# A change to a kernel

A Trainium2 kernel in raw Bass. Each change is traced through the code before it is run; then its result is given, and at the end why.

## The inputs

The reference program's inputs, by name, type and shape:

~~~text
x: float32 [16, 56, 512]
ctx_4096: float32 [16, 1500, 512]
L0_xattn_Wq: float32 [512, 512]
L0_xattn_bq: float32 [512]
L0_xattn_Wk: float32 [512, 512]
L0_xattn_bk: float32 [512]
L0_ffn_gate_w: float32 [16, 512]
L0_ffn_bias: float32 [16]
L0_ffn_Wg: float32 [16, 256, 512]
L0_ffn_Wu: float32 [16, 256, 512]
L0_ffn_Wd: float32 [16, 512, 256]
L0_ffn_Sg: float32 [256, 512]
L0_ffn_Su: float32 [256, 512]
L0_ffn_Sd: float32 [512, 256]
~~~

## The kernel

This version passes the check below. Parts that the changes do not touch are left out, as marked.

~~~python
import concourse.bass as bass
from concourse import mybir
from contextlib import ExitStack
import numpy as np
BATCH, TEXT, DIM = 16, 56, 512
CTX = 1500
EXPERTS, INNER, TOPK = 16, 256, 4
P = 128
KD = DIM // P
KI = INNER // P
PAIRS = BATCH // 2
HALF = P // 2
PAIR_TOKENS = 2 * TEXT
TOKENS = BATCH * TEXT
ROW_TILE = 125
ROW_TILES = CTX // ROW_TILE
GROUPS = 3
PER_GROUP = ROW_TILES // GROUPS
CHUNKS = 3
CHUNK = CTX // CHUNKS
SPRAY = 112
SCALE = float(DIM) ** -0.5
EPS = 1e-5
REGION = 1024
TILES_MAX = -(-TOKENS // P)
DUMP = EXPERTS * REGION
SLOTS = 4
HELD = 4
AHEAD = 5
RING = 16
WFREE = KD * 2 * INNER + KI * DIM
UP, DOWN = KD * 2 * INNER, KI * DIM
PIECES = KD + KI
FIRST, SECOND, THIRD = (range(i * PIECES // 3, (i + 1) * PIECES // 3) for i in range(3))
C_ID, C_TRI, C_IOTA, C_REGION = 0, P, 2 * P, 2 * P + EXPERTS
C_VALID = C_REGION + EXPERTS
C_DUMP = C_VALID + 1
C_STEP = C_DUMP + TOPK
C_TOK = C_STEP + 1
C_THR = C_TOK + 1
C_ALL = C_THR + TILES_MAX
class Chain:
    def __init__(self, eng, sem):
        self.eng, self.sem, self.base, self.n = eng, sem, 0, 0
    def mark(self, ins):
        ins.then_inc(self.sem, 1)
        self.n += 1
    def link(self, ins):
        self.mark(ins)
        self.eng.wait_ge(self.sem, self.base + self.n)
    def body(self, start, i, per):
        self.base, self.n = start + i * per, 0
    def now(self):
        return self.base + self.n
def moe_attention_kernel(nc, x, ctx, ctx_t, wq, bq, wk, bk, gate_t, gate_b, experts, shared,
# ... lines 56 to 59 left out
    ALU, ACT, AX = mybir.AluOpType, mybir.ActivationFunctionType, mybir.AxisListType
    h_rows = nc.dram_tensor("h_rows", [TOKENS + P, DIM], fp32, kind="Internal").ap()
    entries = nc.dram_tensor("entries", [DUMP + PAIRS * TOPK * P, 2], i32, kind="Internal").ap()
    x_v = x.rearrange("(r b) t d -> b t r d", b=2)
    ctx_flat = ctx.rearrange("b t d -> (b t) d")
    es = ExitStack()
    with es:
        def sb(name, shape, dt=fp32):
            return es.enter_context(nc.sbuf_tensor(name, shape, dt))
        def sem(name):
            return es.enter_context(nc.semaphore(name))
        def before(name, shape, later):
            with nc.sbuf_tensor(name, shape, fp32) as first:
                pass
            left = int(np.prod(shape[1:]))
            seconds = []
            for part, n, dt in later:
                seconds.append(sb(part, [P, n], dt))
                left -= n
            assert left >= 0
            if left:
                sb(f"{name}_rest", [P, left])
            return first, seconds
# ... lines 83 to 85 left out
        ctx_rows, split_parts = before("ctx_rows", [P, GROUPS, 2, PER_GROUP * DIM], (
            ("up_hi0", UP, f32r), ("up_lo0", UP, f32r), ("up_hi1", UP, f32r), ("up_lo1", UP, f32r),
            ("down_hi0", DOWN, f32r), ("down_lo0", DOWN, f32r), ("down_hi1", DOWN, f32r), ("down_lo1", DOWN, f32r)))
        with nc.sbuf_tensor("h_t", [P, PAIRS * KD * P], fp32) as h_t:
            pass
        w_qk, (slot3, down_hi3) = before("w_qk", [P, 2 * KD * DIM], (("slot3", WFREE, fp32), ("down_hi3", DOWN, f32r)))
        down_lo3 = sb("down_lo3", [P, DOWN], f32r)
        xs = sb("xs", [P, PAIRS, DIM])
        w_fold = sb("w_fold", [P, KD, DIM])
        fold_cols = sb("fold_cols", [P, 2 * KD + 1])
        shared_sb = sb("shared_sb", [P, WFREE])
        gate_sb = sb("gate_sb", [P, KD, EXPERTS])
        gate_bias = sb("gate_bias", [P, EXPERTS])
        bq_sb = sb("bq_sb", [P, KD])
        bk_sb = sb("bk_sb", [P, KD])
        cst = sb("cst", [P, C_ALL])
# ... lines 102 to 105 left out
        xn = sb("xn", [P, DIM])
        xn_t = sb("xn_t", [P, KD, P])
        g_t = sb("g_t", [P, KD, P])
        probs, (half_tanh, gated_rows, z_rows, zt_hi_cols, zt_lo_cols) = before("probs", [P, CTX], (
            ("half_tanh", INNER, fp32), ("gated_rows", INNER, fp32), ("z_rows", INNER, fp32),
            ("zt_hi", KI * P, f32r), ("zt_lo", KI * P, f32r)))
        zt_hi, zt_lo = (v[:, :].rearrange("p (k n) -> p k n", k=KI) for v in (zt_hi_cols, zt_lo_cols))
        probs_t, (y_sb,) = before("probs_t", [P, ROW_TILES * P], (("y_sb", 2 * DIM, fp32),))
# ... lines 114 to 126 left out
        row_sum = sb("row_sum", [P, 1])
        row_inv = sb("row_inv", [P, 1])
        c_sb = sb("c_sb", [P, 1])
        g_exp = sb("g_exp", [P, EXPERTS])
        g_exp1 = sb("g_exp1", [P, EXPERTS])
        g_sig = sb("g_sig", [P, EXPERTS])
        g_score = sb("g_score", [P, EXPERTS])
# ... lines 134 to 155 left out
        turn = sb("turn", [1, EXPERTS, EXPERTS])
# ... lines 157 to 168 left out
        ident = cst[:, C_ID:C_ID + P]
# ... lines 170 to 172 left out
        scores = es.enter_context(nc.psum_tensor("scores", [P, CHUNKS, 512], fp32))
        b3, b4, b5, b6, b7 = (es.enter_context(nc.psum_tensor(n, [P, 512], fp32))
                              for n in ("b3", "b4", "b5", "b6", "b7"))
        x_loaded, c_loaded = sem("x_loaded"), sem("c_loaded")
        wq_loaded, wk_loaded, sh_loaded = sem("wq_loaded"), sem("wk_loaded"), sem("sh_loaded")
        shared_loaded = sem("shared_loaded")
        cols_loaded = [sem(f"cols_loaded{k}") for k in range(KD)]
        rows_loaded = [sem(f"rows_loaded{g}") for g in range(GROUPS)]
        cols_used, rows_used = sem("cols_used"), sem("rows_used")
        init_ready, init_stored = sem("init_ready"), sem("init_stored")
        var_ready, rstd_ready, xn_ready = sem("var_ready"), sem("rstd_ready"), sem("xn_ready")
        xt_ready, xnt_ready = sem("xt_ready"), sem("xnt_ready")
        fold_ready, folded, g_ready, gt_ready, c_read = (sem("fold_ready"), sem("folded"), sem("g_ready"),
                                                         sem("gt_ready"), sem("c_read"))
        scores_ready, bias_ready, probs_ready = sem("scores_ready"), sem("bias_ready"), sem("probs_ready")
        pt_ready, ptt_ready, attended_ready = sem("pt_ready"), sem("ptt_ready"), sem("attended_ready")
        x1_ready, h_ready, ht_ready, htt_ready = sem("x1_ready"), sem("h_ready"), sem("ht_ready"), sem("htt_ready")
        gate_ready, gexp_ready, mask_ready = sem("gate_ready"), sem("gexp_ready"), sem("mask_ready")
# ... lines 191 to 208 left out
        block = es.enter_context(nc.Block())
        def settle(eng):
            eng.sem_inc(waited, 1)
        def pair_of(turn):
            return (turn + PAIRS - 1) % PAIRS
        def h_t_of(turn):
            return h_t[:, bass.ds(turn * (KD * P), KD * P)].rearrange("p (k n) -> p k n", k=KD)
        up_banks = ((b6, b7), (b5, scores[:, 1, :]))
        y_bank = scores[:, 2, :]
        wq_sb = w_qk[:, 0:KD * DIM].rearrange("p (k n) -> p k n", k=KD)
        wk_sb = w_qk[:, KD * DIM:].rearrange("p (k n) -> p k n", k=KD)
        class Turns:
            def __init__(self, eng, name):
                self.eng = eng
                self.tile, self.now, self.next = (eng.alloc_register(f"{name}_{r}") for r in ("tile", "now", "next"))
                eng.reg_mov(self.tile, 0)
                eng.reg_mov(self.now, self.load(0))
                eng.reg_mov(self.next, self.load(1))
            def load(self, turn):
                return self.eng.value_load(plan[0:1, bass.ds(turn, 1)], min_val=0, max_val=TILES_MAX)
            def count(self, reg):
                return self.eng.snap(reg, min_val=0, max_val=TILES_MAX)
            def t(self, first=0):
                return self.eng.snap(self.tile, min_val=first, max_val=EXPERTS * TILES_MAX)
# ... lines 233 to 235 left out
        def piece(s, i):
            if i < KD:
                at = slice(i * 2 * INNER, (i + 1) * 2 * INNER)
                return expert_w[s][:, at], [part[:, at] for part in up_parts[s % 2]]
            at = slice((i - KD) * DIM, (i - KD + 1) * DIM)
            return expert_w[s][:, UP + at.start:UP + at.stop], [part[:, at] for part in down_parts[s]]
        @block.sync
        def _(sp):
            for i in range(2):
                sp.sem_inc(entry_loaded[i], 16)
            sp.dma_start(cst[:], consts).then_inc(c_loaded, 16)
            sp.dma_start(wq_sb, wq).then_inc(wq_loaded, 16)
            sp.dma_start(wk_sb, wk).then_inc(wk_loaded, 16)
            sp.dma_start(bq_sb[:], bq).then_inc(wq_loaded, 16)
            sp.dma_start(bk_sb[:], bk).then_inc(wk_loaded, 16)
            for b in range(2):
                sp.dma_start(xs[HALF * b:HALF * b + TEXT, 0:1, :], x_v[b][:, PAIRS - 1:PAIRS, :]).then_inc(x_loaded, 16)
                sp.dma_start(xs[HALF * b:HALF * b + TEXT, 1:PAIRS, :], x_v[b][:, 0:PAIRS - 1, :]).then_inc(x_loaded, 16)
            for b in range(2):
                sp.dma_start(xs[HALF * b + TEXT:HALF * (b + 1), :, :], entry_init[1]).then_inc(x_loaded, 16)
            def load_cols(r, k):
                sp.dma_start(ctx_cols[:, k * 2 * CTX:(k + 1) * 2 * CTX],
                             ctx_t[bass.ds(r, 1), k, :, :].rearrange("a p n -> (a p) n")).then_inc(cols_loaded[k], 16)
            def rows_of(r, b, g, parts):
                at = ctx_flat[bass.ds(r * (2 * CTX) + b * CTX, parts * ROW_TILES), :]
                return at.rearrange("(p g c) d -> g p (c d)", g=GROUPS, c=PER_GROUP)[g]
            def load_rows(r, g, last=False):
                for b in range(2):
                    if last and b == 1:
                        rows = rows_of(r, b, g, ROW_TILE)
                        for part in (slice(0, SPRAY), slice(SPRAY, ROW_TILE)):
                            sp.dma_start(ctx_rows[part, g, b, :], rows[part]).then_inc(rows_loaded[g], 16)
                    else:
                        sp.dma_start(ctx_rows[:, g, b, :], rows_of(r, b, g, P)).then_inc(rows_loaded[g], 16)
            first_pair = pair_of(0)
            for k in range(KD):
                load_cols(first_pair, k)
            for g in range(GROUPS):
                load_rows(first_pair, g, last=True)
            sp.dma_start(gate_sb[:], gate_t).then_inc(sh_loaded, 16)
            sp.dma_start(gate_bias[:], gate_b.to_broadcast([P, EXPERTS])).then_inc(sh_loaded, 16)
            sp.wait_ge(init_ready, 1)
            sp.dma_start(h_rows[TOKENS:TOKENS + P, :], zero_rows[:]).then_inc(init_stored, 16)
            with sp.Fori(0, PAIRS - 1) as r:
# ... lines 280 to 282 left out
                for g in range(GROUPS):
                    sp.wait_ge(rows_used, r * GROUPS + (g + 1))
                    load_rows(r, g)
            sp.dma_start(shared_sb[:], shared).then_inc(shared_loaded, 16)
            def load_weights(s, e):
                src = experts[e] if isinstance(e, int) else experts[bass.ds(e, 1), :, :].rearrange("a p n -> (a p) n")
                sp.dma_start(expert_w[s], src).then_inc(expert_loaded[s], 16)
                settle(sp)
            def load_entries(e, j):
# ... lines 292 to 296 left out
                for i in range(2):
                    with (sp.If(parity > 0) if i else sp.If(parity < 1)):
                        sp.wait_ge(entry_loaded[i], sp.snap((tv // 2 + 1) * 16))
                        settle(sp)
                        sp.dma_start(ring[:, bass.ds(slot, 1), :].rearrange("p a c -> p (a c)"),
                                     entries[bass.ds(at, P), :]).then_inc(entry_loaded[i], 16)
                sp.reg_add(t, t, 1)
            sp.wait_ge(cols_used, KD * PAIRS)
# ... lines 305 to 341 left out
        def _(pool):
# ... lines 343 to 352 left out
            def power(i):
                pool.wait_ge(var_ready, i + 1)
                nc.gpsimd.tensor_tensor(rstd[:], var_eps[:], neg_half[:], ALU.pow).then_inc(rstd_ready, 1)
            def scatter(r):
                pool.wait_ge(entries_ready, r + 1)
                settle(pool)
                for k in range(TOPK):
                    nc.gpsimd.indirect_dma_start(
                        entries[:, :], bass.IndirectOffsetOnAxis(ap=place[:, r, k:k + 1], axis=0),
                        entry[:, r, k, :], None).then_inc(entries_stored, 16)
# ... lines 363 to 366 left out
                power(p * 2)
                power(p * 2 + 1)
            power(2 * PAIRS - 2)
            pool.wait_ge(rows_loaded[GROUPS - 1], PAIRS * 32 + 16)
            scatter(0)
            power(2 * PAIRS - 1)
            for r in range(1, PAIRS):
# ... lines 374 to 379 left out
            def gather(t):
                pool.wait_ge(entry_loaded[0], (t // 2 + 2) * 16)
                settle(pool)
                pool.wait_ge(entry_loaded[1], ((t + 1) // 2 + 1) * 16)
                nc.gpsimd.tensor_copy(take_at[:], ring[:, bass.ds(t % RING, 1), 0]).then_inc(pool_step, 1)
            def one_of(t, count, start):
                if isinstance(t, int):
# ... lines 387 to 407 left out
            def add(t):
                pool.wait_ge(added, (t + 2) * 16)
                settle(pool)
                one_of(t, 2, lambda i: nc.gpsimd.indirect_dma_start(
                    out[:, :], bass.IndirectOffsetOnAxis(ap=add_at[:, 0:1], axis=0), y_sb[:, i * DIM:(i + 1) * DIM], None,
                    compute_op=ALU.add).then_inc(added, 16))
            def add_index(t):
                nc.gpsimd.tensor_copy(add_at[:], ring[:, bass.ds(t % RING, 1), 0]).then_inc(entry_free, 1)
            def take(t):
                pool.wait_ge(gathered, t * 16)
                gather(t)
                pool.wait_ge(pool_step, t + 2)
                gather_start(t)
# ... lines 421 to 440 left out
        def _(pe):
            def transposes(bank, src):
                for k in range(KD):
                    last = nc.tensor.transpose(bank[:, k * P:(k + 1) * P], src[:, k * P:(k + 1) * P], ident)
                return last
            def x_transpose(p, bank):
                pe.wait_ge(xn_ready, p + 1)
                transposes(bank, xn).then_inc(xt_ready, 1)
            def fold():
                pe.wait_ge(wq_loaded, 32)
                pe.wait_ge(wk_loaded, 32)
                for m, bank in enumerate((scores[:, 0, :], scores[:, 1, :], scores[:, 2, :], b6[:, :])):
                    for k in range(KD):
                        last = nc.tensor.matmul(bank, wq_sb[:, k, m * P:(m + 1) * P], wk_sb[:, k, :],
                                                start=(k == 0), stop=(k == KD - 1))
                    last.then_inc(fold_ready, 1)
                for col in range(2 * KD):
                    w, vec = ((wk_sb, bq_sb), (wq_sb, bk_sb))[col // KD]
                    at = col % KD * P
                    for k in range(KD):
                        nc.tensor.matmul(b7[:, col:col + 1], w[:, k, at:at + P], vec[:, k:k + 1],
                                         start=(k == 0), stop=(k == KD - 1))
                for k in range(KD):
                    last = nc.tensor.matmul(b7[:, 2 * KD:2 * KD + 1], bq_sb[:, k:k + 1].to_broadcast([P, P]),
                                            bk_sb[:, k:k + 1], start=(k == 0), stop=(k == KD - 1))
                last.then_inc(fold_ready, 1)
            def project(p):
                pe.wait_ge(xnt_ready, p + 1)
                for m in range(KD):
                    for k in range(KD):
                        last = nc.tensor.matmul(b7[:, m * P:(m + 1) * P], w_fold[:, k, m * P:(m + 1) * P],
                                                xn_t[:, k, :], start=(k == 0), stop=(k == KD - 1))
                last.then_inc(g_ready, 1)
            def project_bias(p):
                for k in range(KD):
                    last = nc.tensor.matmul(b3[:, 32:33], xn_t[:, k, :], fold_cols[:, KD + k:KD + k + 1],
                                            start=(k == 0), stop=(k == KD - 1))
                last.then_inc(g_ready, 1)
            def score(p):
                pe.wait_ge(gt_ready, p + 1)
                pe.wait_ge(probs_ready, p)
                for k in range(KD):
                    pe.wait_ge(cols_loaded[k], (p + 1) * 16)
                    for n in range(CHUNKS):
                        for b in range(2):
                            at = (2 * k + b) * CTX + n * CHUNK
                            last = nc.tensor.matmul(scores[HALF * b:HALF * (b + 1), n, 0:CHUNK],
                                                    g_t[:, k, HALF * b:HALF * (b + 1)],
                                                    ctx_cols[:, at:at + CHUNK],
                                                    start=(k == 0), stop=(k == KD - 1))
                    last.then_inc(cols_used, 1)
            def transpose_probs(p, g):
                bank = (b4, b5)[g % 2]
                if g == 0:
                    pe.wait_ge(probs_ready, p + 1)
                if g == 2:
                    pe.wait_ge(ptt_ready, p * GROUPS + 1)
                for c in range(PER_GROUP):
                    at = (g * PER_GROUP + c) * ROW_TILE
                    last = nc.tensor.transpose(bank[0:ROW_TILE, c * P:(c + 1) * P],
                                               probs[:, at:at + ROW_TILE], ident)
                last.then_inc(pt_ready, 1)
            def attend(p):
                for g in range(GROUPS):
                    pe.wait_ge(ptt_ready, p * GROUPS + (g + 1))
                    pe.wait_ge(rows_loaded[g], (p + 1) * 32 + 16)
                    for c in range(PER_GROUP):
                        for b in range(2):
                            at = (g * PER_GROUP + c) * P + HALF * b
                            first, end = g + c == 0, g * PER_GROUP + c == ROW_TILES - 1
                            last = nc.tensor.matmul(b3[HALF * b:HALF * (b + 1), :],
                                                    probs_t[0:ROW_TILE, at:at + HALF],
                                                    ctx_rows[0:ROW_TILE, g, b, c * DIM:(c + 1) * DIM],
                                                    start=first, stop=end)
                    last.then_inc(rows_used, 1)
            def h_transpose(r):
                pe.wait_ge(h_ready, r + 1)
                transposes(b4, h).then_inc(ht_ready, 1)
            def gate(r):
                pe.wait_ge(htt_ready, r + 1)
                for k in range(KD):
                    last = nc.tensor.matmul(b3[:, 0:EXPERTS], (h_t_of(r) if isinstance(r, int) else h_t_now)[:, k, :], gate_sb[:, k, :],
                                            start=(k == 0), stop=(k == KD - 1))
                last.then_inc(gate_ready, 1)
            def ranks(r):
                pe.wait_ge(mask_ready, r + 1)
                nc.tensor.matmul(scores[:, 0, 0:EXPERTS], tri[:], mask[:], start=True, stop=True)
                nc.tensor.matmul(scores[:, 0, EXPERTS:2 * EXPERTS], ones[:], mask[:], start=True, stop=True
                                 ).then_inc(rank_ready, 1)
# ... lines 530 to 550 left out
            fold()
            pe.wait_ge(c_loaded, 16)
            x_transpose(0, b5)
            pe.wait_ge(folded, 1)
            project(0)
            project_bias(0)
            score(0)
            x_transpose(1, b5)
            pe.wait_ge(gt_ready, 1)
            project(1)
            pe.wait_ge(c_read, 1)
            project_bias(1)
            for g in range(GROUPS):
                transpose_probs(0, g)
            pe.wait_ge(sh_loaded, 32)
            pe.wait_ge(c_read, 2)
            attend(0)
            with pe.Fori(1, PAIRS - 1) as p:
                score(p)
                h_transpose(p - 1)
                x_transpose(p + 1, b5)
                gate(p - 1)
                project(p + 1)
                pe.wait_ge(gexp_ready, p)
                project_bias(p + 1)
                pe.wait_ge(gt_ready, p + 2)
                pe.wait_ge(probs_ready, p + 1)
                ranks(p - 1)
                transpose_probs(p, 0)
                transpose_probs(p, 1)
                pe.wait_ge(c_read, p + 2)
                transpose_probs(p, 2)
                attend(p)
                pe.wait_ge(rank_read, p)
            last_pair = PAIRS - 1
            score(last_pair)
# ... lines 587 to 594 left out
            transpose_probs(last_pair, 2)
            pe.wait_ge(gexp_ready, last_pair)
            attend(last_pair)
            up(1)
# ... lines 599 to 609 left out
            def tile_transpose(t):
                pe.wait_ge(now_ready, t + 1)
                transposes(b4, taken_now).then_inc(taken_used, 1)
            def three(bank, n, hi, w_hi, w_lo, blocks, lo, lo_ready, t):
                def part(a, w, k, start=False, stop=False):
                    return nc.tensor.matmul(bank[:, :], a[:, k, :], w[:, k * n:(k + 1) * n], start=start, stop=stop)
                for k in range(blocks):
# ... lines 617 to 623 left out
            def tile_up(t, s):
                pe.wait_ge(taken_hi_ready, t + 1)
                settle(pe)
                three(b6, 2 * INNER, taken_hi, *up_parts[s % 2], KD, taken_lo, taken_lo_ready, t + 1
                      ).then_inc(gu_ready, 1)
# ... lines 629 to 686 left out
        def _(act):
            def copy_x_t(p, bank):
                act.wait_ge(xt_ready, p + 1)
                nc.scalar.copy(xn_t[:].rearrange("p k n -> p (k n)"), bank[:, :]).then_inc(xnt_ready, 1)
            def softmax(p):
                act.wait_ge(bias_ready, p + 1)
                nc.scalar.activation(probs[:].rearrange("p (n c) -> p n c", n=CHUNKS), scores[:, :, 0:CHUNK],
                                     ACT.Exp, bias=exp_bias[:], scale=SCALE, accum_out=row_sum[:]
                                     ).then_inc(probs_ready, 1)
            def copy_probs_t(p):
                for g in range(GROUPS):
                    act.wait_ge(pt_ready, p * GROUPS + (g + 1))
                    nc.scalar.copy(probs_t[0:ROW_TILE, g * PER_GROUP * P:(g + 1) * PER_GROUP * P],
                                   (b4, b5)[g % 2][0:ROW_TILE, :]).then_inc(ptt_ready, 1)
            def copy_h_t(r):
                act.wait_ge(ht_ready, r + 2)
                kept = nc.scalar.copy(h_t[:, bass.ds(r * (KD * P), KD * P)], b4[:, :])
                if isinstance(r, int):
                    kept.then_inc(htt_ready, 1)
                else:
                    nc.scalar.copy(h_t_now[:].rearrange("p k n -> p (k n)"), b4[:, :]).then_inc(htt_ready, 1)
            def store_pair(r, src, dst, done):
                for b in range(2):
                    at = pair_of(r) * PAIR_TOKENS + b * TEXT
                    if not isinstance(r, int):
                        at = act.snap(at, min_val=0, max_val=TOKENS - TEXT)
                    act.dma_start(dst[bass.ds(at, TEXT), :],
                                  src[HALF * b:HALF * b + TEXT, :]).then_inc(done, 16)
            def gate_exp(r):
                act.wait_ge(gate_ready, r + 1)
                nc.scalar.activation(g_exp[:], b3[:, 0:EXPERTS], ACT.Exp, scale=-1.0).then_inc(gexp_ready, 1)
            def up_tanh(uses):
                for i in range(KI):
# ... lines 720 to 724 left out
            def store_acc(r):
                act.wait_ge(acc_ready, r + 1)
                store_pair(r, acc, out, acc_stored)
            def split_hi(s, blocks):
                for i in blocks:
                    src, (hi, _) = piece(s, i)
                    nc.scalar.copy(hi, src).then_inc(hi_ready, 1)
            for done, n in ((h_stored, 16), (acc_stored, 16), (ysb_ready, 1)):
                act.sem_inc(done, n)
            for m in range(2):
                act.wait_ge(fold_ready, m + 1)
                nc.scalar.copy(w_fold[:, m, :], scores[:, m, :]).then_inc(folded_half, 1)
            copy_x_t(0, b5)
            copy_x_t(1, b5)
            softmax(0)
            copy_probs_t(0)
            with act.Fori(1, PAIRS - 1) as p:
                act.wait_ge(h_ready, p)
                store_pair(p - 1, h, h_rows, h_stored)
                copy_h_t(p - 1)
                copy_x_t(p + 1, b5)
# ... lines 746 to 764 left out
            store_acc(1)
            act.wait_ge(rows_used, GROUPS * PAIRS)
            act.wait_ge(expert_loaded[0], 16)
            for r in range(4, PAIRS):
# ... lines 769 to 779 left out
            def taken_to_hi(t):
                act.wait_ge(taken_used, t + 1)
                settle(act)
                nc.scalar.copy(taken_hi[:].rearrange("p k n -> p (k n)"), b4[:, :]).then_inc(taken_hi_ready, 1)
# ... lines 784 to 843 left out
        def _(dve):
            ch = Chain(dve, dve_step)
            def normalise(i, src, dst, done):
                settle(dve)
                ch.link(nc.vector.bn_stats(stats[:], src))
                settle(dve)
                ch.link(nc.vector.bn_aggr(mean_var[:], stats[:]))
                nc.vector.tensor_scalar_add(var_eps[:], mean_var[:, 1:2], EPS).then_inc(var_ready, 1)
                dve.wait_ge(rstd_ready, i + 1)
                nc.vector.tensor_scalar(dst[:], src, mean_var[:, 0:1], rstd[:], ALU.subtract, ALU.mult
                                        ).then_inc(done, 1)
            def pair_x(p):
                return xs[:, bass.ds(p, 1), :].rearrange("p a n -> p (a n)")
            def norm_x(p, i):
                if not isinstance(p, int) or p > 0:
                    dve.wait_ge(xt_ready, p)
                normalise(i, pair_x(p), xn, xn_ready)
            def finish_attention(r, i):
                dve.wait_ge(probs_ready, r + 1)
                ch.link(nc.vector.reciprocal(row_inv[:], row_sum[:]))
                dve.wait_ge(rows_used, (r + 1) * GROUPS)
                nc.vector.scalar_tensor_tensor(pair_x(r), b3[:, :], row_inv[:], pair_x(r), ALU.mult, ALU.add
                                               ).then_inc(x1_ready, 1)
                dve.wait_ge(x1_ready, r + 1)
                dve.wait_ge(h_stored, r * 32 + 16)
                dve.wait_ge(ht_ready, r + 1)
                normalise(i, pair_x(r), h, h_ready)
            def score_max(p):
                dve.wait_ge(cols_used, (p + 1) * KD)
                ch.link(nc.vector.reduce_max(row_max[:], scores[:, :, 0:CHUNK], axis=AX.XY))
                dve.wait_ge(c_read, p + 1)
                ch.link(nc.vector.tensor_scalar(max_c[:], row_max[:], c_sb[:], -SCALE, ALU.add, ALU.mult))
                nc.vector.scalar_tensor_tensor(exp_bias[:], c_sb[:], SCALE, max_c[:], ALU.mult, ALU.add
                                               ).then_inc(bias_ready, 1)
            def add_g_bias(p):
                dve.wait_ge(g_ready, 2 * p + 1)
                nc.vector.tensor_tensor(g_t[:], b7[:, :].rearrange("p (k n) -> p k n", k=KD),
                                        fold_cols[:, 0:KD].unsqueeze(2).to_broadcast([P, KD, P]), ALU.add
                                        ).then_inc(gt_ready, 1)
            def read_c(p):
                dve.wait_ge(g_ready, 2 * p + 2)
                dve.wait_ge(bias_ready, p)
                nc.vector.tensor_tensor(c_sb[:], b3[:, 32:33], fold_cols[:, 2 * KD:], ALU.add).then_inc(c_read, 1)
            def entries_of(r):
                return entry[:, bass.ds(r, 1), :, :].rearrange("p a k c -> p (a k) c")
            def route(r):
                dve.wait_ge(gexp_ready, r + 1)
                ch.link(nc.vector.tensor_scalar_add(g_exp1[:], g_exp[:], 1.0))
                ch.link(nc.vector.reciprocal(g_sig[:], g_exp1[:]))
                ch.link(nc.vector.tensor_tensor(g_score[:], g_sig[:], gate_bias[:], ALU.add))
                settle(dve)
                ch.link(nc.vector.max(top[:], g_score[:]))
                settle(dve)
                ch.link(nc.vector.max_index(top_i[:], top[:], g_score[:]))
                ch.mark(nc.vector.reduce_sum(w_sum[:], top[:, 0:TOPK], axis=AX.X))
                ch.link(nc.vector.tensor_copy(top_f[:], top_i[:, 0:TOPK]))
                ch.link(nc.vector.tensor_tensor(onehot[:], iota16.unsqueeze(1).to_broadcast([P, TOPK, EXPERTS]),
                                                top_f[:].unsqueeze(2).to_broadcast([P, TOPK, EXPERTS]),
                                                ALU.is_equal))
                ch.link(nc.vector.reduce_sum(picked[:], onehot[:].rearrange("p k e -> p e k"), axis=AX.X))
                nc.vector.tensor_scalar(mask[:], picked[:], valid, None, ALU.mult).then_inc(mask_ready, 1)
                ch.link(nc.vector.tensor_scalar_add(w_inv[:], w_sum[:], 1e-20))
                ch.link(nc.vector.reciprocal(w_sum[:], w_inv[:]))
                nc.vector.tensor_scalar(entries_of(r)[:, :, 1].bitcast(fp32), top[:, 0:TOPK], w_sum[:], None, ALU.mult)
# ... lines 908 to 919 left out
            def silu_times_up(uses):
                if uses > 1:
                    dve.wait_ge(y_ready, uses - 1)
                for i in range(KI):
# ... lines 924 to 927 left out
                    nc.vector.scalar_tensor_tensor(z[:, uses % 2, i, :], gated[:, i, :], 0.5, bank[:, P:2 * P],
                                                   ALU.mult, ALU.mult).then_inc(z_ready, 1)
            def add_shared(r):
                dve.wait_ge(y_ready, r + 1)
                dve.wait_ge(acc_stored, r * 32 + 16)
                nc.vector.tensor_tensor(acc[:], y_bank, pair_x(r), ALU.add).then_inc(acc_ready, 1)
            dve.wait_ge(c_loaded, 16)
            nc.vector.tensor_copy(tri[:], cst[:, C_TRI:C_TRI + P])
            nc.vector.memset(ones[:], 1.0)
# ... lines 937 to 939 left out
            for i in range(PAIRS):
                ch.link(nc.vector.tensor_scalar_add(token[:, i:i + 1], cst[:, C_TOK:C_TOK + 1],
                                                    float(pair_of(i) * PAIR_TOKENS)))
            dve.wait_ge(x_loaded, 96)
            norm_x(0, 0)
            for m, bank in ((2, scores[:, 2, :]), (3, b6[:, :])):
                dve.wait_ge(fold_ready, m + 1)
                nc.vector.tensor_copy(w_fold[:, m, :], bank)
            dve.wait_ge(fold_ready, KD + 1)
            dve.wait_ge(folded_half, 2)
            nc.vector.tensor_copy(fold_cols[:], b7[:, 0:2 * KD + 1]).then_inc(folded, 1)
            dve.wait_ge(folded, 1)
            add_g_bias(0)
            read_c(0)
            norm_x(1, 1)
            score_max(0)
            add_g_bias(1)
            read_c(1)
            dve.wait_ge(sh_loaded, 32)
            def body(p):
                finish_attention(p - 1, p * 2)
                if not isinstance(p, int):
                    norm_x(p + 1, p * 2 + 1)
                score_max(p)
                route(p - 1)
                if not isinstance(p, int):
                    add_g_bias(p + 1)
                    read_c(p + 1)
            start, per = ch.now(), 22
            with dve.Fori(1, PAIRS - 1) as p:
                ch.body(start, p - 1, per)
                body(p)
# ... lines 972 to 1091 left out
def kernel(**inputs):
# ... lines 1093 to 1097 left out
    def split(w):
        return w.reshape(KD, P, -1).transpose(1, 0, 2)
# ... lines 1100 to 1118 left out
    for name, v in arrays.items():
        v = np.ascontiguousarray(v)
        ins[f"in_{name}"] = v
        aps[name] = nc.dram_tensor(f"in_{name}", v.shape, mybir.dt.from_np(v.dtype), kind="ExternalInput").ap()
    out = nc.dram_tensor("out_0", [TOKENS + P, DIM], mybir.dt.float32, kind="ExternalOutput").ap()
# ... lines 1124 to 1129 left out
~~~

## The check

Each version is built for the chip and then run in the instruction-level simulator with its race detector on. The run must end, and the outputs must be finite and agree with the reference within bounds. A version can fail by a data race, a semaphore race, a deadlock, NaN or inf, wrong values, a read of memory that it has not written, or a refusal by the build. The simulator fills memory that was never written with NaN and refuses most reads of bytes that still belong to an earlier tile. The race detector takes semaphore waits and drains, with what follows from them, as order. Queue order serves between TensorE's matmuls and transposes, except in the row-tile case below; on another engine it does not order a compute instruction's write after an earlier compute instruction's read, whatever the distance. It also counts as data races, when nothing orders them, two engines on one PSUM bank and 32-partition quadrant, reads included; two matmuls from different row tiles of one tiling mode into one bank and quadrant; and two Pool instructions in which different Q7 cores both read or both write the same 16 partitions, the cores being counted from each operand's start partition. A wait on an engine's compute instruction covers its earlier compute instructions. Most reads of SBUF or PSUM bytes last written under another tensor's name are refused, padding included.

## Change 1, to the kernel above

~~~diff
--- before.py
+++ after.py
@@ -14,11 +14,11 @@
 TOKENS = BATCH * TEXT
 ROW_TILE = 125
 ROW_TILES = CTX // ROW_TILE
+SHIFT = P - ROW_TILE
 GROUPS = 3
 PER_GROUP = ROW_TILES // GROUPS
 CHUNKS = 3
 CHUNK = CTX // CHUNKS
-SPRAY = 112
 SCALE = float(DIM) ** -0.5
 EPS = 1e-5
 REGION = 1024
@@ -92,7 +92,8 @@
         down_lo3 = sb("down_lo3", [P, DOWN], f32r)
         xs = sb("xs", [P, PAIRS, DIM])
         w_fold = sb("w_fold", [P, KD, DIM])
-        fold_cols = sb("fold_cols", [P, 2 * KD + 1])
+        fold_cols = sb("fold_cols", [P, KD + 1])
+        c_row = sb("c_row", [P, DIM])
         shared_sb = sb("shared_sb", [P, WFREE])
         gate_sb = sb("gate_sb", [P, KD, EXPERTS])
         gate_bias = sb("gate_bias", [P, EXPERTS])
@@ -106,7 +107,7 @@
         xn = sb("xn", [P, DIM])
         xn_t = sb("xn_t", [P, KD, P])
         g_t = sb("g_t", [P, KD, P])
-        probs, (half_tanh, gated_rows, z_rows, zt_hi_cols, zt_lo_cols) = before("probs", [P, CTX], (
+        probs, (half_tanh, gated_rows, z_rows, zt_hi_cols, zt_lo_cols) = before("probs", [P, ROW_TILES * P], (
             ("half_tanh", INNER, fp32), ("gated_rows", INNER, fp32), ("z_rows", INNER, fp32),
             ("zt_hi", KI * P, f32r), ("zt_lo", KI * P, f32r)))
         zt_hi, zt_lo = (v[:, :].rearrange("p (k n) -> p k n", k=KI) for v in (zt_hi_cols, zt_lo_cols))
@@ -127,6 +128,7 @@
         row_sum = sb("row_sum", [P, 1])
         row_inv = sb("row_inv", [P, 1])
         c_sb = sb("c_sb", [P, 1])
+        c_sum = sb("c_sum", [P, 1])
         g_exp = sb("g_exp", [P, EXPERTS])
         g_exp1 = sb("g_exp1", [P, EXPERTS])
         g_sig = sb("g_sig", [P, EXPERTS])
@@ -174,7 +176,7 @@
         b3, b4, b5, b6, b7 = (es.enter_context(nc.psum_tensor(n, [P, 512], fp32))
                               for n in ("b3", "b4", "b5", "b6", "b7"))
         x_loaded, c_loaded = sem("x_loaded"), sem("c_loaded")
-        wq_loaded, wk_loaded, sh_loaded = sem("wq_loaded"), sem("wk_loaded"), sem("sh_loaded")
+        w_loaded, b_loaded, sh_loaded = [sem(f"w_loaded{k}") for k in range(KD)], sem("b_loaded"), sem("sh_loaded")
         shared_loaded = sem("shared_loaded")
         cols_loaded = [sem(f"cols_loaded{k}") for k in range(KD)]
         rows_loaded = [sem(f"rows_loaded{g}") for g in range(GROUPS)]
@@ -182,8 +184,8 @@
         init_ready, init_stored = sem("init_ready"), sem("init_stored")
         var_ready, rstd_ready, xn_ready = sem("var_ready"), sem("rstd_ready"), sem("xn_ready")
         xt_ready, xnt_ready = sem("xt_ready"), sem("xnt_ready")
-        fold_ready, folded, g_ready, gt_ready, c_read = (sem("fold_ready"), sem("folded"), sem("g_ready"),
-                                                         sem("gt_ready"), sem("c_read"))
+        fold_ready, folded, g_ready, gt_ready = (sem("fold_ready"), sem("folded"), sem("g_ready"),
+                                                         sem("gt_ready"))
         scores_ready, bias_ready, probs_ready = sem("scores_ready"), sem("bias_ready"), sem("probs_ready")
         pt_ready, ptt_ready, attended_ready = sem("pt_ready"), sem("ptt_ready"), sem("attended_ready")
         x1_ready, h_ready, ht_ready, htt_ready = sem("x1_ready"), sem("h_ready"), sem("ht_ready"), sem("htt_ready")
@@ -211,10 +213,22 @@
             eng.sem_inc(waited, 1)
         def pair_of(turn):
             return (turn + PAIRS - 1) % PAIRS
+        def load_x(eng, turn):
+            for b in range(2):
+                at = pair_of(turn) if isinstance(turn, int) else turn - 1
+                eng.dma_start(xs[HALF * b:HALF * b + TEXT, bass.ds(turn, 1), :], x_v[b][:, bass.ds(at, 1), :]
+                              ).then_inc(x_loaded, 16)
+        def skip_of(turn):
+            return SHIFT if isinstance(turn, int) and turn == 0 else 0
+        def rows_in(turn):
+            return ROW_TILE + skip_of(turn)
         def h_t_of(turn):
             return h_t[:, bass.ds(turn * (KD * P), KD * P)].rearrange("p (k n) -> p k n", k=KD)
+        fold_banks = (scores[:, 0, :], scores[:, 1, :], scores[:, 2, :], b6[:, :])
         up_banks = ((b6, b7), (b5, scores[:, 1, :]))
         y_bank = scores[:, 2, :]
+        probs_slots = probs[:, :].rearrange("p (n c q) -> p n c q", n=CHUNKS, q=P)
+        probs_of_rows = probs_slots[:, :, :, SHIFT:]
         wq_sb = w_qk[:, 0:KD * DIM].rearrange("p (k n) -> p k n", k=KD)
         wk_sb = w_qk[:, KD * DIM:].rearrange("p (k n) -> p k n", k=KD)
         class Turns:
@@ -243,37 +257,25 @@
         def _(sp):
             for i in range(2):
                 sp.sem_inc(entry_loaded[i], 16)
-            sp.dma_start(cst[:], consts).then_inc(c_loaded, 16)
-            sp.dma_start(wq_sb, wq).then_inc(wq_loaded, 16)
-            sp.dma_start(wk_sb, wk).then_inc(wk_loaded, 16)
-            sp.dma_start(bq_sb[:], bq).then_inc(wq_loaded, 16)
-            sp.dma_start(bk_sb[:], bk).then_inc(wk_loaded, 16)
-            for b in range(2):
-                sp.dma_start(xs[HALF * b:HALF * b + TEXT, 0:1, :], x_v[b][:, PAIRS - 1:PAIRS, :]).then_inc(x_loaded, 16)
-                sp.dma_start(xs[HALF * b:HALF * b + TEXT, 1:PAIRS, :], x_v[b][:, 0:PAIRS - 1, :]).then_inc(x_loaded, 16)
-            for b in range(2):
-                sp.dma_start(xs[HALF * b + TEXT:HALF * (b + 1), :, :], entry_init[1]).then_inc(x_loaded, 16)
+            for k in range(KD):
+                sp.dma_start(wq_sb[:, k, :], wq[:, k, :]).then_inc(w_loaded[k], 16)
+                sp.dma_start(wk_sb[:, k, :], wk[:, k, :]).then_inc(w_loaded[k], 16)
+            load_x(sp, 0)
+            load_x(sp, 1)
             def load_cols(r, k):
                 sp.dma_start(ctx_cols[:, k * 2 * CTX:(k + 1) * 2 * CTX],
                              ctx_t[bass.ds(r, 1), k, :, :].rearrange("a p n -> (a p) n")).then_inc(cols_loaded[k], 16)
-            def rows_of(r, b, g, parts):
-                at = ctx_flat[bass.ds(r * (2 * CTX) + b * CTX, parts * ROW_TILES), :]
-                return at.rearrange("(p g c) d -> g p (c d)", g=GROUPS, c=PER_GROUP)[g]
-            def load_rows(r, g, last=False):
+            def load_rows(r, g, skip=0):
                 for b in range(2):
-                    if last and b == 1:
-                        rows = rows_of(r, b, g, ROW_TILE)
-                        for part in (slice(0, SPRAY), slice(SPRAY, ROW_TILE)):
-                            sp.dma_start(ctx_rows[part, g, b, :], rows[part]).then_inc(rows_loaded[g], 16)
-                    else:
-                        sp.dma_start(ctx_rows[:, g, b, :], rows_of(r, b, g, P)).then_inc(rows_loaded[g], 16)
+                    rows = ctx_flat[bass.ds(r * (2 * CTX) + (b * CTX - skip * ROW_TILES), P * ROW_TILES), :]
+                    sp.dma_start(ctx_rows[:, g, b, :],
+                                 rows.rearrange("(p g c) d -> g p (c d)", g=GROUPS, c=PER_GROUP)[g]
+                                 ).then_inc(rows_loaded[g], 16)
             first_pair = pair_of(0)
             for k in range(KD):
                 load_cols(first_pair, k)
             for g in range(GROUPS):
-                load_rows(first_pair, g, last=True)
-            sp.dma_start(gate_sb[:], gate_t).then_inc(sh_loaded, 16)
-            sp.dma_start(gate_bias[:], gate_b.to_broadcast([P, EXPERTS])).then_inc(sh_loaded, 16)
+                load_rows(first_pair, g, SHIFT)
             sp.wait_ge(init_ready, 1)
             sp.dma_start(h_rows[TOKENS:TOKENS + P, :], zero_rows[:]).then_inc(init_stored, 16)
             with sp.Fori(0, PAIRS - 1) as r:
@@ -367,7 +369,7 @@
                 power(p * 2)
                 power(p * 2 + 1)
             power(2 * PAIRS - 2)
-            pool.wait_ge(rows_loaded[GROUPS - 1], PAIRS * 32 + 16)
+            pool.wait_ge(rows_loaded[GROUPS - 1], PAIRS * 32)
             scatter(0)
             power(2 * PAIRS - 1)
             for r in range(1, PAIRS):
@@ -447,22 +449,26 @@
                 pe.wait_ge(xn_ready, p + 1)
                 transposes(bank, xn).then_inc(xt_ready, 1)
             def fold():
-                pe.wait_ge(wq_loaded, 32)
-                pe.wait_ge(wk_loaded, 32)
-                for m, bank in enumerate((scores[:, 0, :], scores[:, 1, :], scores[:, 2, :], b6[:, :])):
-                    for k in range(KD):
+                for k in range(KD):
+                    pe.wait_ge(w_loaded[k], 32)
+                    for m, bank in enumerate(fold_banks):
                         last = nc.tensor.matmul(bank, wq_sb[:, k, m * P:(m + 1) * P], wk_sb[:, k, :],
                                                 start=(k == 0), stop=(k == KD - 1))
-                    last.then_inc(fold_ready, 1)
-                for col in range(2 * KD):
-                    w, vec = ((wk_sb, bq_sb), (wq_sb, bk_sb))[col // KD]
-                    at = col % KD * P
+                        if k == KD - 1:
+                            last.then_inc(fold_ready, 1)
+                pe.wait_ge(b_loaded, 32)
+                for m in range(KD):
                     for k in range(KD):
-                        nc.tensor.matmul(b7[:, col:col + 1], w[:, k, at:at + P], vec[:, k:k + 1],
-                                         start=(k == 0), stop=(k == KD - 1))
+                        last = nc.tensor.matmul(b7[:, m:m + 1], wk_sb[:, k, m * P:(m + 1) * P], bq_sb[:, k:k + 1],
+                                                start=(k == 0), stop=(k == KD - 1))
                 for k in range(KD):
-                    last = nc.tensor.matmul(b7[:, 2 * KD:2 * KD + 1], bq_sb[:, k:k + 1].to_broadcast([P, P]),
+                    last = nc.tensor.matmul(b7[:, KD:KD + 1], bq_sb[:, k:k + 1].to_broadcast([P, P]),
                                             bk_sb[:, k:k + 1], start=(k == 0), stop=(k == KD - 1))
+                last.then_inc(fold_ready, 1)
+            def fold_c():
+                for k in range(KD):
+                    last = nc.tensor.matmul(b3[:, :], bk_sb[:, k:k + 1].to_broadcast([P, P]), wq_sb[:, k, :],
+                                            start=(k == 0), stop=(k == KD - 1))
                 last.then_inc(fold_ready, 1)
             def project(p):
                 pe.wait_ge(xnt_ready, p + 1)
@@ -470,11 +476,6 @@
                     for k in range(KD):
                         last = nc.tensor.matmul(b7[:, m * P:(m + 1) * P], w_fold[:, k, m * P:(m + 1) * P],
                                                 xn_t[:, k, :], start=(k == 0), stop=(k == KD - 1))
-                last.then_inc(g_ready, 1)
-            def project_bias(p):
-                for k in range(KD):
-                    last = nc.tensor.matmul(b3[:, 32:33], xn_t[:, k, :], fold_cols[:, KD + k:KD + k + 1],
-                                            start=(k == 0), stop=(k == KD - 1))
                 last.then_inc(g_ready, 1)
             def score(p):
                 pe.wait_ge(gt_ready, p + 1)
@@ -496,21 +497,20 @@
                 if g == 2:
                     pe.wait_ge(ptt_ready, p * GROUPS + 1)
                 for c in range(PER_GROUP):
-                    at = (g * PER_GROUP + c) * ROW_TILE
-                    last = nc.tensor.transpose(bank[0:ROW_TILE, c * P:(c + 1) * P],
-                                               probs[:, at:at + ROW_TILE], ident)
+                    at, n = (g * PER_GROUP + c) * P + SHIFT - skip_of(p), rows_in(p)
+                    last = nc.tensor.transpose(bank[0:n, c * P:(c + 1) * P], probs[:, at:at + n], ident)
                 last.then_inc(pt_ready, 1)
             def attend(p):
                 for g in range(GROUPS):
                     pe.wait_ge(ptt_ready, p * GROUPS + (g + 1))
-                    pe.wait_ge(rows_loaded[g], (p + 1) * 32 + 16)
+                    pe.wait_ge(rows_loaded[g], (p + 1) * 32)
                     for c in range(PER_GROUP):
                         for b in range(2):
                             at = (g * PER_GROUP + c) * P + HALF * b
                             first, end = g + c == 0, g * PER_GROUP + c == ROW_TILES - 1
                             last = nc.tensor.matmul(b3[HALF * b:HALF * (b + 1), :],
-                                                    probs_t[0:ROW_TILE, at:at + HALF],
-                                                    ctx_rows[0:ROW_TILE, g, b, c * DIM:(c + 1) * DIM],
+                                                    probs_t[0:rows_in(p), at:at + HALF],
+                                                    ctx_rows[0:rows_in(p), g, b, c * DIM:(c + 1) * DIM],
                                                     start=first, stop=end)
                     last.then_inc(rows_used, 1)
             def h_transpose(r):
@@ -553,17 +553,14 @@
             x_transpose(0, b5)
             pe.wait_ge(folded, 1)
             project(0)
-            project_bias(0)
+            fold_c()
             score(0)
             x_transpose(1, b5)
             pe.wait_ge(gt_ready, 1)
             project(1)
-            pe.wait_ge(c_read, 1)
-            project_bias(1)
             for g in range(GROUPS):
                 transpose_probs(0, g)
             pe.wait_ge(sh_loaded, 32)
-            pe.wait_ge(c_read, 2)
             attend(0)
             with pe.Fori(1, PAIRS - 1) as p:
                 score(p)
@@ -571,15 +568,13 @@
                 x_transpose(p + 1, b5)
                 gate(p - 1)
                 project(p + 1)
-                pe.wait_ge(gexp_ready, p)
-                project_bias(p + 1)
                 pe.wait_ge(gt_ready, p + 2)
                 pe.wait_ge(probs_ready, p + 1)
                 ranks(p - 1)
                 transpose_probs(p, 0)
                 transpose_probs(p, 1)
-                pe.wait_ge(c_read, p + 2)
                 transpose_probs(p, 2)
+                pe.wait_ge(gexp_ready, p)
                 attend(p)
                 pe.wait_ge(rank_read, p)
             last_pair = PAIRS - 1
@@ -690,14 +685,14 @@
                 nc.scalar.copy(xn_t[:].rearrange("p k n -> p (k n)"), bank[:, :]).then_inc(xnt_ready, 1)
             def softmax(p):
                 act.wait_ge(bias_ready, p + 1)
-                nc.scalar.activation(probs[:].rearrange("p (n c) -> p n c", n=CHUNKS), scores[:, :, 0:CHUNK],
+                nc.scalar.activation(probs_of_rows, scores[:, :, 0:CHUNK].rearrange("p n (c q) -> p n c q", q=ROW_TILE),
                                      ACT.Exp, bias=exp_bias[:], scale=SCALE, accum_out=row_sum[:]
                                      ).then_inc(probs_ready, 1)
             def copy_probs_t(p):
                 for g in range(GROUPS):
                     act.wait_ge(pt_ready, p * GROUPS + (g + 1))
-                    nc.scalar.copy(probs_t[0:ROW_TILE, g * PER_GROUP * P:(g + 1) * PER_GROUP * P],
-                                   (b4, b5)[g % 2][0:ROW_TILE, :]).then_inc(ptt_ready, 1)
+                    nc.scalar.copy(probs_t[0:rows_in(p), g * PER_GROUP * P:(g + 1) * PER_GROUP * P],
+                                   (b4, b5)[g % 2][0:rows_in(p), :]).then_inc(ptt_ready, 1)
             def copy_h_t(r):
                 act.wait_ge(ht_ready, r + 2)
                 kept = nc.scalar.copy(h_t[:, bass.ds(r * (KD * P), KD * P)], b4[:, :])
@@ -729,6 +724,13 @@
                 for i in blocks:
                     src, (hi, _) = piece(s, i)
                     nc.scalar.copy(hi, src).then_inc(hi_ready, 1)
+            act.dma_start(cst[:], consts).then_inc(c_loaded, 16)
+            for b in range(2):
+                act.dma_start(xs[HALF * b + TEXT:HALF * (b + 1), :, :], entry_init[1]).then_inc(x_loaded, 16)
+            act.dma_start(bq_sb[:], bq).then_inc(b_loaded, 16)
+            act.dma_start(bk_sb[:], bk).then_inc(b_loaded, 16)
+            act.dma_start(gate_sb[:], gate_t).then_inc(sh_loaded, 16)
+            act.dma_start(gate_bias[:], gate_b.to_broadcast([P, EXPERTS])).then_inc(sh_loaded, 16)
             for done, n in ((h_stored, 16), (acc_stored, 16), (ysb_ready, 1)):
                 act.sem_inc(done, n)
             for m in range(2):
@@ -739,6 +741,7 @@
             softmax(0)
             copy_probs_t(0)
             with act.Fori(1, PAIRS - 1) as p:
+                load_x(act, p + 1)
                 act.wait_ge(h_ready, p)
                 store_pair(p - 1, h, h_rows, h_stored)
                 copy_h_t(p - 1)
@@ -855,6 +858,7 @@
             def pair_x(p):
                 return xs[:, bass.ds(p, 1), :].rearrange("p a n -> p (a n)")
             def norm_x(p, i):
+                dve.wait_ge(x_loaded, p * 32 + 64)
                 if not isinstance(p, int) or p > 0:
                     dve.wait_ge(xt_ready, p)
                 normalise(i, pair_x(p), xn, xn_ready)
@@ -871,19 +875,19 @@
             def score_max(p):
                 dve.wait_ge(cols_used, (p + 1) * KD)
                 ch.link(nc.vector.reduce_max(row_max[:], scores[:, :, 0:CHUNK], axis=AX.XY))
-                dve.wait_ge(c_read, p + 1)
                 ch.link(nc.vector.tensor_scalar(max_c[:], row_max[:], c_sb[:], -SCALE, ALU.add, ALU.mult))
                 nc.vector.scalar_tensor_tensor(exp_bias[:], c_sb[:], SCALE, max_c[:], ALU.mult, ALU.add
                                                ).then_inc(bias_ready, 1)
             def add_g_bias(p):
-                dve.wait_ge(g_ready, 2 * p + 1)
+                dve.wait_ge(g_ready, p + 1)
                 nc.vector.tensor_tensor(g_t[:], b7[:, :].rearrange("p (k n) -> p k n", k=KD),
                                         fold_cols[:, 0:KD].unsqueeze(2).to_broadcast([P, KD, P]), ALU.add
                                         ).then_inc(gt_ready, 1)
-            def read_c(p):
-                dve.wait_ge(g_ready, 2 * p + 2)
-                dve.wait_ge(bias_ready, p)
-                nc.vector.tensor_tensor(c_sb[:], b3[:, 32:33], fold_cols[:, 2 * KD:], ALU.add).then_inc(c_read, 1)
+            def row_bias(p):
+                dve.wait_ge(xn_ready, p + 1)
+                ch.link(nc.vector.scalar_tensor_tensor(z[:, :, :, :].rearrange("p a k n -> p (a k n)"), xn[:], 1.0,
+                                                       c_row[:], ALU.mult, ALU.mult, accum_out=c_sum[:]))
+                ch.link(nc.vector.tensor_tensor(c_sb[:], c_sum[:], fold_cols[:, KD:], ALU.add))
             def entries_of(r):
                 return entry[:, bass.ds(r, 1), :, :].rearrange("p a k c -> p (a k) c")
             def route(r):
@@ -940,21 +944,23 @@
             for i in range(PAIRS):
                 ch.link(nc.vector.tensor_scalar_add(token[:, i:i + 1], cst[:, C_TOK:C_TOK + 1],
                                                     float(pair_of(i) * PAIR_TOKENS)))
-            dve.wait_ge(x_loaded, 96)
+            ch.link(nc.vector.memset(probs_slots[:, :, :, 0:SHIFT], 0.0))
             norm_x(0, 0)
-            for m, bank in ((2, scores[:, 2, :]), (3, b6[:, :])):
+            for m in range(2, KD):
                 dve.wait_ge(fold_ready, m + 1)
-                nc.vector.tensor_copy(w_fold[:, m, :], bank)
+                nc.vector.tensor_copy(w_fold[:, m, :], fold_banks[m])
             dve.wait_ge(fold_ready, KD + 1)
             dve.wait_ge(folded_half, 2)
-            nc.vector.tensor_copy(fold_cols[:], b7[:, 0:2 * KD + 1]).then_inc(folded, 1)
+            nc.vector.tensor_copy(fold_cols[:], b7[:, 0:KD + 1]).then_inc(folded, 1)
             dve.wait_ge(folded, 1)
             add_g_bias(0)
-            read_c(0)
+            dve.wait_ge(fold_ready, KD + 2)
+            ch.link(nc.vector.tensor_copy(c_row[:], b3[:, :]))
+            row_bias(0)
             norm_x(1, 1)
             score_max(0)
+            row_bias(1)
             add_g_bias(1)
-            read_c(1)
             dve.wait_ge(sh_loaded, 32)
             def body(p):
                 finish_attention(p - 1, p * 2)
@@ -964,8 +970,8 @@
                 route(p - 1)
                 if not isinstance(p, int):
                     add_g_bias(p + 1)
-                    read_c(p + 1)
-            start, per = ch.now(), 22
+                    row_bias(p + 1)
+            start, per = ch.now(), 24
             with dve.Fori(1, PAIRS - 1) as p:
                 ch.body(start, p - 1, per)
                 body(p)
~~~

### Trace

1. The diff, in order.
- Constants: `SHIFT` = 3 is added and `SPRAY` goes.
- `fold_cols` shrinks to 5 columns. `c_row` [P, 512] and `c_sum` [P, 1] are new, and `probs` grows from 1500 to 1536 columns.
- `wq_loaded`/`wk_loaded` become `w_loaded[k]` and `b_loaded`; `c_read` goes.
- New helpers: `load_x`, `skip_of`, `rows_in`, `fold_banks`, `probs_slots`, `probs_of_rows`.
- SP: weights come in per k and x for turns 0 and 1 only; context rows shift by `skip`; constants and biases leave this queue.
- Pool: the last `rows_loaded` count becomes `PAIRS * 32`.
- PE: `fold` runs k outermost, `fold_c` writes b3, `project_bias` goes, `transpose_probs` and `attend` use `rows_in`, and the `gexp_ready` wait moves.
- ACT: softmax writes a 4-D view, six DMAs start there, and `load_x(act, p + 1)` is in the loop.
- DVE: `norm_x` waits on `x_loaded`, `row_bias` replaces `read_c`, a memset fills the gaps of `probs`, and `per` becomes 24.

2. Space: does `before("probs", ...)` still hold its parts? 3·256 + 2·256 = 1280 ≤ 1536, so the assert holds. Growth is about 2 KiB per partition, and the total cannot be formed from the printed lines.

3. Weights. `w_loaded[k]` gets 16 from wq and 16 from wk, and `pe.wait_ge(w_loaded[k], 32)` needs both. `b_loaded` and `sh_loaded` get 32 in all, and each is waited for at 32. These counts need every DMA on their semaphore.

4. Fold. Four groups are open at once. Does a `start` clear another's bits? The targets are scores banks 0, 1, 2 and b6: four banks, and the Trainium skill's PSUM page limits the clear to the bank written. `fold_ready` reaches 4 at k = 3, 5 after the b7 columns, and 6 after `fold_c`. ACT waits for 1 and 2, DVE for 3, 4, 5 and 6. `project(0)` writes b7 only after `folded`, which follows DVE's b7 read.

5. b3. `fold_c` fills it and DVE copies it with `ch.link(nc.vector.tensor_copy(c_row[:], b3[:, :]))` after count 6. The next writer is `attend(0)`, behind `ptt_ready`, hence softmax, hence `bias_ready` 1, which DVE raises after that link. In the loop `gate(p - 1)` writes b3, ACT reads it, and `pe.wait_ge(gexp_ready, p)` now stands directly before `attend(p)`. Ordered.

6. Rows for turn 0 (pair 7). b = 0 starts at 21000 − 36 = 20964 and ends at 22500. b = 1 starts at 22464 and ends at 24000, the tensor's end. Partition 3 is the batch's first row. `transpose_probs(0, g)` takes 128 columns from `at = tile*128`; columns 0 to 2 are zero by the memset, so partitions 0 to 2 add zero times finite rows. Other turns take 125 columns from offset 3 with partitions 0 to 124. For r = 6, b = 1, rows 19500 to 21036 are inside. `attend` counts 32, 64, ..., 256 match two DMAs per turn.

7. Are the zero columns written under `probs` before they are read? The memset is linked on DVE; PE's `probs_ready` follows ACT's softmax, which follows DVE's `bias_ready`. Softmax writes offsets 3 to 127 of each slot, so the zeros stay. Its views match: 3 × 4 × 125, as 500 = 4·125.

8. `row_bias`. Is the write of `c_sb` ordered after the earlier `score_max` read, now that the wait on `bias_ready` is gone? The first `ch.link` in `row_bias` waits for a later DVE instruction than that read, and such a wait covers earlier ones. `xn` is ready by `xn_ready` and is not rewritten until after that link. Two links are added per body, and 22 + 2 = 24 matches `per`. The allocation of `z` is left out; the printed use `z[:, uses % 2, i, :]` is consistent with 512 columns, and no verdict rests on it.

9. `g_t` and b7. `add_g_bias(1)` follows `score_max(0)`, which waits for `cols_used` 4, so PE has finished reading `g_t`. `add_g_bias(p)` waits for `g_ready` p + 1, and each `project` now raises it once. `project(p + 1)` comes after `score(p)`'s `gt_ready` wait, so b7 has been read.

10. `x_loaded`, first trip. Increments of 16 at startup: `load_x(sp, 0)` gives two, `load_x(sp, 1)` two, and ACT's padding loop `xs[HALF * b + TEXT:HALF * (b + 1), :, :]` two. Six DMAs, 96 in all, from two queues, and no wait stands between the four on SP or between them and ACT's. The old `dve.wait_ge(x_loaded, 96)` needed all six. The new line is `dve.wait_ge(x_loaded, p * 32 + 64)`; for p = 0 it is 64.

11. Can 64 arrive without the data `norm_x(0)` reads? It needs turn 0's two loads (32) and the two pads (32). Turn 1's loads are in flight on the same semaphore. Four SP completions also give 64 with both pads missing, and turn 1 plus the pads gives 64 with turn 0 missing.

12. Does anything close it? Before `norm_x(0)` DVE waits only on `c_loaded` among the printed DMA semaphores. `cst` is issued on ACT ahead of the pads, so it says nothing of them. Issue order on SP does not help: the Trainium skill's DMA page says completion is not FIFO per issuing engine, and warns that two DMAs in flight sharing one semaphore can fill each other's count. So this wait can be met by different increments, and `bn_stats` on `pair_x(0)` is then not ordered after the writes to xs.

13. Later trips. `norm_x(1)` waits for 96, all six. `load_x(act, 2)` is issued after ACT's softmax(0), which follows `bias_ready` 1, raised by DVE after `norm_x(1)`. `norm_x(2)` needs 128, the whole total by then. `load_x(act, 3)` follows `copy_x_t(2)`, which follows `xn_ready` 3. At p = 6 turn 7 loads pair 6 and `norm_x(7)` waits for 288 = 96 + 6·32. Only trip 0 is loose.

14. Weighing. The one fault found is the wait for 64 while 96 are outstanding. It is present on every schedule as an ambiguous wait, early in the kernel. The data race on xs is its consequence, and wrong or unwritten data would depend on timing. The forecast is a semaphore race reported on `x_loaded`, with a data race on `xs` as the nearest alternative.

Verdict before the run: it fails with a semaphore race (chance of passing: 8 in 100).

### Result

The version failed with a semaphore race.

~~~text
SemaphoreRace: DVE (I-4262) waits for semaphore $100 x_loaded >= 64, which can be met by Activation (I-2724) (incremented it to 16), Activation (I-2725) (incremented it to 32), SP (I-62) (incremented it to 48), SP (I-63) (incremented it to 64) and also by SP (I-62) (incremented it to 48), SP (I-63) (incremented it to 64), SP (I-64) (incremented it to 80), SP (I-65) (incremented it to 96): on hardware the wait may pass after either.
~~~

## Trying a fix

Steps 10 to 12 found this fault: `x_loaded >= 64` can be met by Activation I-2724 and I-2725 with SP I-62 and I-63, or by SP I-62 to I-65. The first trip's four DMAs need a semaphore that turn 1's loads never raise.

~~~diff
--- before.py
+++ after.py
@@ -177,4 +177,5 @@
                               for n in ("b3", "b4", "b5", "b6", "b7"))
         x_loaded, c_loaded = sem("x_loaded"), sem("c_loaded")
+        x_first = sem("x_first")
         w_loaded, b_loaded, sh_loaded = [sem(f"w_loaded{k}") for k in range(KD)], sem("b_loaded"), sem("sh_loaded")
         shared_loaded = sem("shared_loaded")
@@ -215,8 +216,9 @@
             return (turn + PAIRS - 1) % PAIRS
         def load_x(eng, turn):
+            done = x_first if isinstance(turn, int) and turn == 0 else x_loaded
             for b in range(2):
                 at = pair_of(turn) if isinstance(turn, int) else turn - 1
                 eng.dma_start(xs[HALF * b:HALF * b + TEXT, bass.ds(turn, 1), :], x_v[b][:, bass.ds(at, 1), :]
-                              ).then_inc(x_loaded, 16)
+                              ).then_inc(done, 16)
         def skip_of(turn):
             return SHIFT if isinstance(turn, int) and turn == 0 else 0
@@ -727,5 +729,5 @@
             act.dma_start(cst[:], consts).then_inc(c_loaded, 16)
             for b in range(2):
-                act.dma_start(xs[HALF * b + TEXT:HALF * (b + 1), :, :], entry_init[1]).then_inc(x_loaded, 16)
+                act.dma_start(xs[HALF * b + TEXT:HALF * (b + 1), :, :], entry_init[1]).then_inc(x_first, 16)
             act.dma_start(bq_sb[:], bq).then_inc(b_loaded, 16)
             act.dma_start(bk_sb[:], bk).then_inc(b_loaded, 16)
@@ -859,6 +861,8 @@
                 return xs[:, bass.ds(p, 1), :].rearrange("p a n -> p (a n)")
             def norm_x(p, i):
-                dve.wait_ge(x_loaded, p * 32 + 64)
-                if not isinstance(p, int) or p > 0:
+                if isinstance(p, int) and p == 0:
+                    dve.wait_ge(x_first, 64)
+                else:
+                    dve.wait_ge(x_loaded, p * 32)
                     dve.wait_ge(xt_ready, p)
                 normalise(i, pair_x(p), xn, xn_ready)
~~~

`x_first` receives exactly 64, from turn 0's two loads and the two pads, so its wait needs all four. `x_loaded` then reaches 32 for turn 1 and `p * 32` for turn p, and each later pair of loads is issued after the preceding turn's wait. The pads stay covered by the first wait. The risks are one more semaphore, a left-out use of `x_loaded`, and a second fault in the changed `row_bias` or row loads; the printed counts there agree. Chance of passing: 82 in 100.

The patched version passed the check.

The pass, in the simulator and not on a chip, confirms that `x_first` with 64 and `x_loaded` with `p * 32` leave no ambiguous count. The patch cures the fault: turn 0's pair and the pads have 64 as their whole total, so `norm_x(0)` still need not wait for turn 1. It costs one more semaphore. The feared second fault in `row_bias` or the row loads did not show.

## Why change 1 failed

The rule, from the message, is that a wait must not be met by different sets of increments. In the first kernel `dve.wait_ge(x_loaded, 96)` protected this read, because it needed all six.

A chip could be harmed too. The Trainium skill's DMA page reports stale data from DMAs that fill each other's count, so `bn_stats` could read turn 0 rows that have not landed.

The trace in hindsight. The forecast was right. Steps 10 to 12 decided it, and they hold. Of step 11's sets, "Four SP completions also give 64 with both pads missing" is one that the message prints. Its other set, turn 1 with the pads, is sound arithmetic that the message does not print.

Step 13's counts recompute: 96, 128 and 288 are each the whole total issued by then. One count is false: step 1 says that six DMAs start on ACT, but the diff's six `act.dma_start` lines start seven, as the pad line runs once for each `b`. Step 10 counts the two pads correctly, so the forecast does not rest on the slip.

The patched version shows no failure at b3, the zero columns, `c_sb` or `per` = 24, the places closed in steps 5, 7 and 8. The data race on `xs` that step 14 names as a consequence is not in the message, and the patched version does not have it.

To carry over. For a wait on a semaphore that several DMAs share, add up every increment that can have arrived before the wait passes, from all queues and earlier trips. If the total exceeds the waited value, and the surplus increments are ordered neither after the wait nor after the increments that it counts, the wait does not say which data has landed.
